# A change to a kernel

A Trainium2 kernel in raw Bass. Each change is traced through the code before it is run; then its result is given, and at the end why.

## The inputs

The reference program's inputs, by name, type and shape:

~~~text
x: float32 [32, 64, 1024]
itok_B_0_15: int32 [32]
condB_coeff: float32 [32]
mask_Bx4096x4096_ik1: int32 [32, 1024, 1024]
L0_cond_weights: float32 [16, 64, 64]
L0_cond2_W: float32 [1024, 1024]
L0_cond2_b: float32 [1024]
L0_ffn_w_int: int8 [1024, 1024]
L0_ffn_w_scale: float32 []
L0_ffn_bias: float32 [1024]
~~~

## The kernel

This version passes the check below. Parts that the changes do not touch are left out, as marked.

~~~python
from contextlib import ExitStack
import numpy as np
import concourse.bass as bass
from concourse import mybir
F32 = mybir.dt.float32
F32R = mybir.dt.float32r
BF16 = mybir.dt.bfloat16
I32 = mybir.dt.int32
I8 = mybir.dt.int8
U32 = mybir.dt.uint32
ALU = mybir.AluOpType
ACT = mybir.ActivationFunctionType
AX = mybir.AxisListType
P = 128
B, C, L = 32, 64, 1024
PAIRS = B * C // P
LAST = PAIRS - 1
HALF = L // 2
KC = L // P
QT = L // 4
TAU = QT + 2
TOPK = 6
NCOND = 16
MAGIC = 12582912.0
STEPS = 2 * KC
CHUNKS = PAIRS * STEPS
R = 12
LEAD = 2
X1_KEPT = PAIRS - 2
W1_CHUNK = CHUNKS - 12
W1_SLOT = W1_CHUNK % R
GAP = 104.0
KEEP = 0.8
DVE_STEPS = (1, 3, 4, 12, 13, 15)
def screen_tables():
    t = np.arange(QT) + 0.5
    k = 2 * np.arange(QT) + 1
    w = 2 * np.pi / L
    fwd = np.cos(w * np.outer(t, k)).reshape(2, P, QT).transpose(1, 0, 2).reshape(P, 2 * QT)
    inv = np.zeros((P, 2, TAU))
    inv[:, :, :QT + 1] = (2 / L * np.cos(w * np.outer(k, np.arange(QT + 1)))).reshape(2, P, QT + 1).transpose(1, 0, 2)
    return (np.ascontiguousarray(fwd, dtype=np.float32), inv.reshape(P, 2 * TAU).astype(np.float32),
            np.eye(P, dtype=np.float32))
def wait(eng, sem, value):
    if value > 0:
        eng.wait_ge(sem, value)
def by_dve(t):
    return (t - LEAD) % STEPS in DVE_STEPS
def dve_signs(t):
    return sum(by_dve(u) for u in range(t + 1))
def act_signs(t):
    return sum(not by_dve(u) for u in range(t + 1))
def rows_of(b):
    return slice(C * b, C * b + C)
def adaln_attn_ffn(nc, x_in, itok, coeff, mask, cond_w, w2t, b2, wqt, w_scale, bias, t_fwd, t_inv, t_eye, out):
    x_rows = x_in.rearrange("(n a) c t -> n (a c) t", a=2)
    out_rows = out.rearrange("(n a) c t -> n (a c) t", a=2)
    mask_units = mask.rearrange("b (u p k) o -> (b u) p k o", k=2, p=P)
    x1_dram = nc.dram_tensor("x1_scratch", (X1_KEPT, P, L), F32, kind="Internal").ap()
    with ExitStack() as ctx:
        place = {}
        def sb(name, shape, dt):
            place[name] = -(-nc.sbuf_base // 32) * 32
            return ctx.enter_context(nc.sbuf_tensor(name, shape, dt))
        def over(earlier, name, shape, dt, skip=0):
            return nc.alloc_sbuf_tensor_at(name, shape, dt, offset=place[earlier] + skip)
        def ps(name, shape):
            return ctx.enter_context(nc.psum_tensor(name, shape, F32))
        def sem(name):
            return ctx.enter_context(nc.semaphore(name))
        w_hi, w_lo = sb("w_hi", [P, KC, L], F32R), sb("w_lo", [P, KC, L], F32R)
        w_raw = over("w_lo", "w_raw", [P, KC, L], F32)
        h2t = sb("h2t", [P, PAIRS, KC, P], F32)
        ring = sb("ring", [P, R, L], F32R)
        ring_i = over("ring", "ring_i", [P, R, L], I32)
        xs = [sb(f"xs{q}", [P, KC, 4, C], F32R) for q in range(2)]
        xw = sb("xw", [P, KC, P], F32R)
# ... lines 78 to 80 left out
        eye = sb("eye", [P, P], F32)
        cond = [sb(f"cond{q}", [P, P], F32) for q in range(2)]
        coef = sb("coef", [P, B], F32)
# ... lines 84 to 98 left out
        prob = sb("prob", [P, 8], F32)
        lag = sb("lag", [P, 8], U32)
        part_sum = sb("part_sum", [P, 2], F32)
        bit_u = over("odd", "bit_u", [P, 10, 8], U32)
        bit, bit_not = (over("odd", name, [P, 10, 8], F32, at) for name, at in (("bit", 320), ("bit_not", 640)))
        spare = [over(f"xs{q}", f"spare{q}", [P, 2, L], F32) for q in range(2)]
        amax_cols = sb("amax_cols", [P, PAIRS + 1], F32)
        wsc, magic = sb("wsc", [P, 1], F32), sb("magic", [P, 1], F32)
        amax, amax_all, zero, rest, quot, xsc, inv_scale, both32 = (
            over("odd", name, [P, 1], F32, 32 * i) for i, name in enumerate(
                ["amax", "amax_all", "zero", "rest", "quot", "xsc", "inv_scale", "both32"]))
        both = over("odd", "both", [P, 1], BF16, 32 * 8)
        fwd_in = over("h2t", "fwd_in", [P, 2 * QT], F32, 15 * 4 * L)
        inv_in = over("h2t", "inv_in", [P, 2 * TAU], F32, 14 * 4 * L)
        x_pair2 = over("h2t", "x_pair2", [P, L], F32, 13 * 4 * L)
        warm = over("h2t", "warm", [P, HALF], BF16, 12 * 4 * L)
        w_words = [over("y", "w_words0", [P, KC // 2, L // 4], I32),
                   over("ring", "w_words1", [P, KC // 2, L // 4], I32, W1_SLOT * 4 * L)]
        w_bf_a = over("xs0", "w_bf_a", [P, KC // 2, L], BF16)
        w_bf_b = over("ring", "w_bf_b", [P, KC // 2, L], BF16, 6 * 4 * L)
        rnd = over("ring", "rnd", [P, 2, L], F32, 8 * 4 * L)
        q8 = over("ring", "q8", [P, 2, KC, P], BF16)
        acc = over("ring", "acc", [P, 2, L], BF16, 4 * L)
        scaled = over("ring", "scaled", [P, 2, L], BF16, 2 * 4 * L)
        back = over("w_hi", "back", [P, PAIRS, L], F32)
        dif = [ps(f"dif{q}", [P, 2, HALF]) for q in range(2)]
        lin = ps("lin", [P, 2, HALF])
        ab = ps("ab", [P, 2, HALF])
        prod = [dif[0], dif[1], lin, ab]
        def quarters(bank):
            return ab[:, bank, :].rearrange("p (k r) -> p k r", k=4)
        def w_bf(k):
            return w_bf_a[:, k, :] if k < KC // 2 else w_bf_b[:, k - KC // 2, :]
        def w_i8(k):
            return w_words[k // (KC // 2)][:].bitcast(I8)[:, k % (KC // 2), :]
        def x_of(pair):
            return x_pair2 if pair == 2 else x[pair % 2]
        def h2_of(pair):
            return h2t[:, pair].rearrange("p k r -> p (k r)")
        def x1_of(pair):
            return x[pair - X1_KEPT][:] if pair >= X1_KEPT else back[:, pair, :]
        tok_in, fwd_land, inv_land, eye_in, const_in, bias_in = map(
            sem, ["tok_in", "fwd_land", "inv_land", "eye_in", "const_in", "bias_in"])
# ... lines 142 to 146 left out
        wq_in, scale_in = [sem("wq_in0"), sem("wq_in1")], sem("scale_in")
        x1_back = [sem(f"x1_back{i}") for i in range(X1_KEPT)]
        stored = [sem(f"stored{i}") for i in range(4)]
        y_mm, dt_mm, f_mm, corr_mm, flag_mm, xt_mm, ht_mm = map(
            sem, ["y_mm", "dt_mm", "f_mm", "corr_mm", "flag_mm", "xt_mm", "ht_mm"])
        sign_used, lin_first, lin_mm = map(sem, ["sign_used", "lin_first", "lin_mm"])
        mm_done, last_mm = sem("mm_done"), sem("last_mm")
        y_sb, dt_sb, sq_sb, exp_sb, xt_hi_sb, xw_sb, act_sign, dif_sb, w_hi_sb = map(
            sem, ["y_sb", "dt_sb", "sq_sb", "exp_sb", "xt_hi_sb", "xw_sb", "act_sign", "dif_sb", "w_hi_sb"])
        last_part_sb, wq_act, first_rnd, rnd_sb, acc_sb, last_acc = map(
            sem, ["last_part_sb", "wq_act", "first_rnd", "rnd_sb", "acc_sb", "last_acc"])
        y_half = sem("y_half")
        warm_sb, odd_sb, fold_sb, other_sb, gap_sb, clear_sb, flag_sb, top_sb, x1_sb, xb_sb, general = map(
            sem, ["warm_sb", "odd_sb", "fold_sb", "other_sb", "gap_sb", "clear_sb", "flag_sb", "top_sb", "x1_sb",
                  "xb_sb", "general"])
        xt_lo_sb, dve_sign, s_sb, h2_sb, ht_sb, amax_sb, w_lo_sb = map(
            sem, ["xt_lo_sb", "dve_sign", "s_sb", "h2_sb", "ht_sb", "amax_sb", "w_lo_sb"])
        last_sum_sb, last_h2_sb, wq_dve, amax_row_sb, sc_sb, scales = map(
            sem, ["last_sum_sb", "last_h2_sb", "wq_dve", "amax_row_sb", "sc_sb", "scales"])
        first_low, first_q, low_sb, q_sb, scaled_sb, res_sb, last_scaled, last_res = map(
            sem, ["first_low", "first_q", "low_sb", "q_sb", "scaled_sb", "res_sb", "last_scaled", "last_res"])
        pool_const, table_sb, amax_all_sb = map(sem, ["pool_const", "table_sb", "amax_all_sb"])
        block = ctx.enter_context(nc.Block())
        @block.sync
        def _(sp):
            def load_mask(u):
                wait(sp, sign_used, 2 * u + 2 - R)
                i = 2 * u % R
                sp.dma_start(ring_i[:, i:i + 2, :], mask_units[u]).then_inc(mask_in[u % (R // 2)], 16)
            def load_cond(pair, b):
                v = sp.value_load(tok[0:1, 2 * pair + b:2 * pair + b + 1], min_val=0, max_val=NCOND - 1)
                if b == 0:
                    wait(sp, y_mm, pair - 1)
                sp.dma_start(cond[pair % 2][rows_of(b), rows_of(b)], cond_w[v]).then_inc(cond_in[pair % 2], 16)
            def load_w(k):
                sp.dma_start(w_raw[:, k, :], w2t[:, k, :]).then_inc(w_in[k], 16)
            sp.dma_start(tok[:], itok.rearrange("(a n) -> a n", a=1)).then_inc(tok_in, 16)
            load_mask(0)
            sp.wait_ge(tok_in, 16)
            sp.wait_ge(pool_const, 2)
            for pair in range(2):
                load_cond(pair, 0)
# ... lines 189 to 197 left out
            load_w(3)
            sp.dma_start(bias_row[:], bias.rearrange("(a n) -> a n", a=1).broadcast_to([P, L])).then_inc(bias_in, 16)
            load_w(4)
            load_mask(4)
# ... lines 202 to 204 left out
            load_w(7)
            sp.dma_start(wsc[:], w_scale.rearrange("(a n) -> a n", a=1).broadcast_to([P, 1])).then_inc(scale_in, 16)
            for p in range(PAIRS):
                n, m = p + 1, p + 2
                for s in range(STEPS):
# ... lines 210 to 216 left out
                    if s == 11 and p == PAIRS - 2:
                        sp.wait_ge(x1_sb, PAIRS)
                        sp.dma_start(w_words[0][:], wqt[:, 0:KC // 2, :]).then_inc(wq_in[0], 16)
                    if s == 5 and p == LAST:
                        sp.wait_ge(sign_used, W1_CHUNK + 1)
                        sp.dma_start(w_words[1][:], wqt[:, KC // 2:KC, :]).then_inc(wq_in[1], 16)
            sp.wait_ge(lin_mm, PAIRS)
            sp.wait_ge(x1_stored[0], 16 * (X1_KEPT // 2))
            sp.wait_ge(x1_stored[1], 16 * (X1_KEPT // 2))
            for pair in range(X1_KEPT):
                sp.dma_start(back[:, pair, :], x1_dram[pair]).then_inc(x1_back[pair], 16)
            for pair in range(PAIRS - 1):
                sp.wait_ge(res_sb, pair + 1)
                sp.dma_start(out_rows[pair], x1_of(pair)).then_inc(stored[pair % 4], 16)
            for i in range(2):
                cols = slice(i * HALF, (i + 1) * HALF)
                sp.wait_ge(last_res, i + 1)
                sp.dma_start(out_rows[LAST][:, cols], x1_of(LAST)[:, cols]).then_inc(stored[3], 16)
            for i in range(4):
                sp.wait_ge(stored[i], 16 * (PAIRS // 4 + (i == 3)))
        @block.tensor
        def _(pe):
            def keep_warm(count, dst, data):
                for _ in range(count):
                    pe.matmul(dst, data[:, 0:P], data, start=True, stop=True)
            def cond_y(m, dst=ab):
                pe.wait_ge(x_in_s[m % 2], 16 * (m // 2 + 1))
                pe.wait_ge(cond_in[m % 2], 32 * (m // 2 + 1))
                if m > 1:
                    pe.wait_ge(xt_hi_sb, 2 * m)
                    pe.wait_ge(xt_lo_sb, 2 * m)
                for i in range(2):
                    mm = pe.matmul(dst[:, i, :], cond[m % 2][:], x_of(m)[:, i * HALF:(i + 1) * HALF], start=True, stop=True)
                mm.then_inc(y_mm, 1)
# ... lines 251 to 263 left out
            def odd_correlation(n):
                pe.wait_ge(sq_sb, n + 1)
                for j in range(2):
                    mm = pe.matmul(ab[:, 0, 0:TAU], power_t[:, j, :], inv[:, j, :], start=(j == 0), stop=(j == 1))
                mm.then_inc(corr_mm, 1)
            def count_clear(n):
                pe.wait_ge(clear_sb, n + 1)
                pe.matmul(ab[0:1, 0, 0:1], clear[:], ones[:], start=True, stop=True).then_inc(flag_mm, 1)
            def transpose_x1(n):
                pe.wait_ge(x1_sb, n + 1)
                if n > 0:
                    wait(pe, ht_sb, 2 * (n - 1))
                for half in range(2):
                    for c in range(4):
                        k = 4 * half + c
                        mm = pe.transpose(quarters(half)[:, c, :], x_of(n)[:, 2 * P * (k // 2) + k % 2:2 * P * (k // 2 + 1):2], eye[:])
                    mm.then_inc(xt_mm, 1)
# ... lines 281 to 286 left out
            def difference(p, s):
# ... lines 288 to 299 left out
                for i in range(2):
                    mm = pe.matmul(dif[par][:, i, :], lhs, ring[:, t % R, i * HALF:(i + 1) * HALF],
                                   start=(c == 0), stop=(c == KC - 1))
                mm.then_inc(sign_used, 1)
            def linear(p, h):
                k, i = h // 2, h % 2
                if h == 0:
                    wait(pe, h2_sb, p)
                if h % 8 == 0:
                    pe.wait_ge(xw_sb, 2 * p + h // 8 + 1)
                if p == 0 and i == 0:
                    pe.wait_ge(w_hi_sb, k + 1)
                    pe.wait_ge(w_lo_sb, k + 1)
                if h == 0 and p == 0:
                    pe.wait_ge(y_sb, 2)
                lo = xs[p % 2][:, k, 1:3, :].rearrange("p a r -> p (a r)")
                cols = slice(i * HALF, (i + 1) * HALF)
                pe.matmul(lin[:, i, :], xw[:, k, :], w_hi[:, k, cols], start=(k == 0), stop=False)
                pe.matmul(lin[:, i, :], xw[:, k, :], w_lo[:, k, cols], start=False, stop=False)
                mm = pe.matmul(lin[:, i, :], lo, w_hi[:, k, cols], start=False, stop=(k == KC - 1))
                if h == 7:
                    mm.then_inc(lin_first, 1)
                if h == 15:
                    mm.then_inc(lin_mm, 1)
            def halves_at(p, s):
                if p == LAST:
                    return {4: [0], 5: [1, 2], 6: [3], 7: [4, 5], 8: [6], 9: [7, 8], 10: [9], 11: [10, 11], 12: [12],
                            13: [13, 14], 14: [15]}.get(s, [])
                if p == LAST - 1:
                    return {5: [0, 1], 6: [2], 7: [3, 4], 8: [5], 9: [6, 7], 10: [8], 11: [9, 10], 12: [11],
                            13: [12, 13], 14: [14], 15: [15]}.get(s, [])
                return [s - 5] if s >= 5 else []
            def linear_at(p, s):
                if s < 4 and 0 < p < LAST:
                    for h in ([11], [12], [13], [14, 15])[s]:
                        linear(p - 1, h)
                for h in halves_at(p, s):
                    linear(p, h)
            pe.wait_ge(warm_sb, 1)
            keep_warm(16, dif[1][:, 0, :], warm[:])
            cond_y(0)
            keep_warm(8, dif[1][:, 0, :], warm[:])
            pe.wait_ge(table_sb, 2)
            fold_transposed(0)
            keep_warm(3, dif[1][:, 0, :], warm[:])
            pe.wait_ge(table_sb, 3)
            spectrum(0)
            keep_warm(3, dif[1][:, 0, :], warm[:])
            pe.wait_ge(table_sb, 4)
            odd_correlation(0)
            keep_warm(4, dif[1][:, 0, :], warm[:])
# ... lines 351 to 355 left out
            for p in range(PAIRS):
                o, n, m = p - 1, p + 1, p + 2
                for s in range(STEPS):
# ... lines 359 to 372 left out
                    if s == 8 and o >= 0:
                        pe.wait_ge(ht_sb, 2 * o + 1)
                        transpose_h2(o, 1, 1)
                    if s == 11 and n < PAIRS:
                        transpose_x1(n)
                    if s == 14 and m < PAIRS:
                        cond_y(m)
            table = inv[:].rearrange("p a t -> p (a t)")[:, 0:HALF]
            pe.wait_ge(s_sb, B - 1)
            keep_warm(12, dif[0][:, 0, :], table)
            pe.wait_ge(ht_sb, 2 * LAST)
            for half in range(2):
                pe.wait_ge(last_h2_sb, half + 1)
                for c in range(4):
                    k = 4 * half + c
                    mm = pe.transpose(quarters(half)[:, c, :], h2t[:, LAST, k, :], eye[:])
                mm.then_inc(ht_mm, 1)
            keep_warm(32, dif[0][:, 0, :], table)
            pe.wait_ge(wq_dve, 5)
            pe.wait_ge(wq_act, 3)
            for pair in range(PAIRS):
                dst, b = prod[pair % 4], pair % 2
                if pair == 0:
                    for k in range(KC):
                        pe.wait_ge(q_sb if k >= KC // 2 else first_q, 1)
                        for i in range(2):
                            mm = pe.matmul(dst[:, i, :], q8[:, b, k, :], w_bf(k)[:, i * HALF:(i + 1) * HALF],
                                           start=(k == 0), stop=(k == KC - 1))
                    mm.then_inc(mm_done, 1)
                    continue
                pe.wait_ge(q_sb, pair + 1)
                wait(pe, acc_sb, pair - 3)
                for i in range(2):
                    for k in range(KC):
                        mm = pe.matmul(dst[:, i, :], q8[:, b, k, :], w_bf(k)[:, i * HALF:(i + 1) * HALF],
                                       start=(k == 0), stop=(k == KC - 1))
                    if pair == LAST:
                        mm.then_inc(last_mm, 1)
                if pair < LAST:
                    mm.then_inc(mm_done, 1)
        @block.scalar
        def _(act):
            def evac_y(m, src=ab):
                act.wait_ge(y_mm, m + 1)
                wait(act, x1_sb, m)
                nc.scalar.activation(y[:].rearrange("p (n c) -> p n c", n=2), src[:], ACT.Copy).then_inc(y_sb, 1)
            def evac_folded(n):
                act.wait_ge(dt_mm, n + 1)
                wait(act, f_mm, n)
                nc.scalar.activation(folded_t[:], quarters(0)[:, 0:2, :], ACT.Copy).then_inc(dt_sb, 1)
            def squares(n):
                act.wait_ge(f_mm, n + 1)
                wait(act, corr_mm, n)
                nc.scalar.activation(power_t[:], quarters(1)[:, 0:2, :], ACT.Square).then_inc(sq_sb, 1)
            def exponentials(n):
                act.wait_ge(top_sb, n + 1)
                nc.scalar.activation(expo[:, 0:TOPK], top[:, 0:TOPK], ACT.Exp, bias=neg_top[:, 0:1],
                                     accum_out=exp_sum[:, 0:1]).then_inc(exp_sb, 1)
# ... lines 431 to 437 left out
            def side_by_side(p, half):
                if half == 0:
                    wait(act, lin_first, p)
                else:
                    wait(act, lin_mm, p)
                ks = slice(4 * half, 4 * half + 4)
                act.wait_ge(xt_hi_sb, 2 * p + half + 1)
                nc.scalar.activation(xw[:, ks, :].rearrange("p k (a r) -> p k a r", a=2), xs[p % 2][:, ks, 0:4:3, :],
                                     ACT.Copy).then_inc(xw_sb, 1)
            def convert(t):
                if t < CHUNKS and not by_dve(t):
                    act.wait_ge(mask_in[t // 2 % (R // 2)], 16 * (t // R + 1))
                    nc.scalar.activation(ring[:, t % R, :], ring_i[:, t % R, :], ACT.Copy, scale=2.0, bias=-1.0)\
                        .then_inc(act_sign, 1)
            def scaled_other_part(b):
                act.wait_ge(sign_used, KC * b + KC)
                r, other_rows = rows_of(b % 2), rows_of(1 - b % 2)
                nc.scalar.activation(h2_of(b // 2)[r, :].rearrange("p (n c) -> p n c", n=2), dif[b % 2][other_rows],
                                     ACT.Copy, scale=coef[other_rows, b:b + 1]).then_inc(dif_sb, 1)
            def weights_high(k):
                act.wait_ge(w_in[k], 16)
                nc.scalar.activation(w_hi[:, k, :], w_raw[:, k, :], ACT.Copy).then_inc(w_hi_sb, 1)
            def integer_weights(k):
                act.wait_ge(wq_in[k // (KC // 2)], 16)
                nc.scalar.activation(w_bf(k), w_i8(k), ACT.Copy).then_inc(wq_act, 1)
            def load_x(pair):
                if pair > 2:
                    act.wait_ge(x1_stored[pair % 2], 16 * (pair // 2))
                act.dma_start(x_of(pair)[:], x_rows[pair]).then_inc(x_in_s[pair % 2], 16)
            def store_x1(n):
                act.wait_ge(xb_sb, n + 1)
                act.dma_start(x1_dram[n], x_of(n)[:]).then_inc(x1_stored[n % 2], 16)
            load_x(0)
            act.dma_start(eye[:], t_eye).then_inc(eye_in, 16)
            act.dma_start(fwd_in[:], t_fwd).then_inc(fwd_land, 16)
            act.dma_start(inv_in[:], t_inv).then_inc(inv_land, 16)
            load_x(1)
            act.wait_ge(y_mm, 1)
            nc.scalar.activation(y[:, HALF:L], ab[:, 1, :], ACT.Copy).then_inc(y_half, 1)
            act.wait_ge(odd_sb, 1)
            nc.scalar.activation(y[:, 0:HALF], ab[:, 0, :], ACT.Copy).then_inc(y_sb, 1)
            evac_folded(0)
            squares(0)
# ... lines 481 to 486 left out
            weights_high(1)
            weights_high(2)
            act.wait_ge(const_in, 32)
            for p in range(PAIRS):
                o, n, m = p - 1, p + 1, p + 2
                for s in range(STEPS):
                    if s == 0 and o >= 0:
                        scaled_other_part(2 * p - 1)
                    if s == 1:
                        side_by_side(p, 0)
                    if s == 3 and n < PAIRS:
                        evac_folded(n)
                    if s == 4:
                        side_by_side(p, 1)
                    if s == 5 and n < PAIRS:
                        squares(n)
                    if s == 10 and n < PAIRS:
                        exponentials(n)
                    if s == 12 and n < PAIRS:
# ... lines 506 to 509 left out
                        evac_y(m)
                    if s == 15 and n < X1_KEPT:
                        store_x1(n)
                    if s == 7 and p == 0:
                        store_x1(0)
                    convert(STEPS * p + s + LEAD)
                    if s == 9:
                        scaled_other_part(2 * p)
                    if p == 0 and s in (2, 3, 4, 6, 8):
                        weights_high({2: 3, 3: 4, 4: 5, 6: 6, 8: 7}[s])
                    if p == LAST and s in (11, 12, 13):
                        act.wait_ge(sign_used, CHUNKS - STEPS + 8)
                        integer_weights({11: 5, 12: 6, 13: 7}[s])
            act.wait_ge(sign_used, CHUNKS)
            act.wait_ge(ht_mm, 2 * LAST)
            for i in range(2):
                nc.scalar.activation(h2_of(LAST)[C:P, i * HALF:(i + 1) * HALF], dif[1][0:C, i, :], ACT.Copy,
                                     scale=coef[0:C, B - 1:B]).then_inc(last_part_sb, 1)
            act.wait_ge(scales, 1)
            def round_h2(pair):
                wait(act, q_sb, pair - 1)
                src = h2t[:, pair].rearrange("p k r -> p (k r)")
                parts = [(slice(0, HALF), first_rnd), (slice(HALF, L), rnd_sb)] if pair == 0 else [(slice(0, L), rnd_sb)]
                for cols, done in parts:
                    nc.scalar.activation(rnd[:, pair % 2, cols], src[:, cols], ACT.Identity, bias=magic[:, 0:1],
                                         scale=inv_scale[:, 0:1]).then_inc(done, 1)
            def evac(pair):
                act.wait_ge(mm_done, pair + 1)
                wait(act, scaled_sb, pair - 1)
                nc.scalar.activation(acc[:, pair % 2, :].rearrange("p (n c) -> p n c", n=2), prod[pair % 4][:],
                                     ACT.Copy).then_inc(acc_sb, 1)
            for pair in range(PAIRS):
                round_h2(pair)
# ... lines 543 to 546 left out
            for i in range(2):
                act.wait_ge(last_mm, i + 1)
                nc.scalar.activation(acc[:, 1, i * HALF:(i + 1) * HALF], prod[LAST % 4][:, i, :], ACT.Copy)\
                    .then_inc(last_acc, 1)
        @block.vector
        def _(dve):
            def folds(m):
                wait(dve, dt_mm, m)
                if m == 0:
                    dve.wait_ge(y_half, 1)
                    first, last = ab[:, 0, :], y[:, HALF:L]
                else:
                    dve.wait_ge(y_sb, m + 1)
                    first, last = y[:, 0:HALF], y[:, HALF:L]
                nc.vector.tensor_tensor(odd[:], first, last, ALU.subtract).then_inc(odd_sb, 1)
                dve.wait_ge(odd_sb, m + 1)
                first, last = odd[:, 0:QT], odd[:, HALF - 1:QT - 1:-1]
                nc.vector.tensor_tensor(fold[:], first, last, ALU.subtract).then_inc(fold_sb, 1)
# ... lines 565 to 577 left out
                def step(ins):
                    done[0] += 1
                    ins.then_inc(general, 1)
                    return done[0]
                def again():
                    dve.sem_clear(general)
                    done[0] = 0
# ... lines 585 to 663 left out
            def add_bias(n):
                if n == 0:
                    dve.wait_ge(bias_in, 16)
                dve.wait_ge(xt_mm, 2 * n + 2)
                nc.vector.tensor_tensor(x_of(n)[:], x_of(n)[:], bias_row[:], ALU.add).then_inc(xb_sb, 1)
            def convert(t):
                if t < CHUNKS and by_dve(t):
                    dve.wait_ge(mask_in[t // 2 % (R // 2)], 16 * (t // R + 1))
                    nc.vector.tensor_scalar(ring[:, t % R, :], ring_i[:, t % R, :], 2.0, -1.0, ALU.mult, ALU.add)\
                        .then_inc(dve_sign, 1)
            def both_parts(b):
                dve.wait_ge(dif_sb, b + 1)
                r = rows_of(b % 2)
                part = h2_of(b // 2)[r, :].rearrange("p (n c) -> p n c", n=2)
                nc.vector.scalar_tensor_tensor(out=part, in0=dif[b % 2][r], scalar=coef[r, b:b + 1], in1=part,
                                               op0=ALU.mult, op1=ALU.add).then_inc(s_sb, 1)
            def add_linear(o):
                dve.wait_ge(s_sb, 2 * o + 2)
                dve.wait_ge(lin_mm, o + 1)
                rows = h2_of(o).rearrange("p (n c) -> p n c", n=2)
                nc.vector.tensor_tensor(rows, lin[:], rows, ALU.add).then_inc(h2_sb, 1)
            def evac_h2(o, half, bank):
                dve.wait_ge(ht_mm, 2 * o + half + 1)
                ks = slice(4 * half, 4 * half + 4)
                nc.vector.tensor_tensor(h2t[:, o, ks, :], quarters(bank),
                                        bias2[:, ks].unsqueeze(2).broadcast_to([P, 4, P]), ALU.add).then_inc(ht_sb, 1)
            def abs_max(o):
                dve.wait_ge(ht_sb, 2 * o + 2)
                nc.vector.tensor_reduce(amax_cols[:, o:o + 1], h2t[:, o].rearrange("p k r -> p (k r)"), AX.X,
                                        ALU.max, apply_absolute_value=True).then_inc(amax_sb, 1)
            def weights_low(k):
                dve.wait_ge(w_hi_sb, k + 1)
                nc.vector.tensor_tensor(w_lo[:, k, :], w_raw[:, k, :], w_hi[:, k, :].bitcast(F32), ALU.subtract)\
                    .then_inc(w_lo_sb, 1)
            def integer_weights(k):
                dve.wait_ge(wq_in[k // (KC // 2)], 16)
                nc.vector.tensor_copy(w_bf(k), w_i8(k)).then_inc(wq_dve, 1)
            nc.vector.memset(warm[:], 1.0).then_inc(warm_sb, 1)
            nc.vector.memset(top[:], 0.0)
# ... lines 703 to 707 left out
            xt_low(0)
            folds(1)
            weights_low(0)
            weights_low(1)
            weights_low(2)
            dve.wait_ge(const_in, 32)
            for p in range(PAIRS):
                o, n, m = p - 1, p + 1, p + 2
                for s in range(STEPS):
                    if p == 0 and s == 5:
                        add_bias(0)
                    if s == 0 and o >= 0:
                        both_parts(2 * p - 1)
                    if s == (0 if p == LAST else 4) and o >= 0:
                        add_linear(o)
                    convert(STEPS * p + s + LEAD)
                    if p == 0 and s in (2, 3, 4, 6, 8):
                        weights_low({2: 3, 3: 4, 4: 5, 6: 6, 8: 7}[s])
                    if s == 7 and n < PAIRS:
                        screen(n)
                    if s == 7 and o >= 0:
                        evac_h2(o, 0, 1)
                    if s == 8 and n < PAIRS:
# ... lines 731 to 737 left out
                    if s == 12 and n < PAIRS:
                        xt_low(n)
                    if s == 13 and n < PAIRS:
                        add_bias(n)
                    if s == 15 and m < PAIRS:
                        folds(m)
                    if p == LAST and s in (5, 6, 11, 12, 14):
                        if s >= 11:
                            dve.wait_ge(sign_used, CHUNKS - STEPS + 8)
                        integer_weights({5: 0, 6: 1, 11: 2, 12: 3, 14: 4}[s])
            dve.wait_ge(lin_mm, PAIRS)
            for i in range(2):
                cols = slice(i * HALF, (i + 1) * HALF)
                dve.wait_ge(last_part_sb, i + 1)
                nc.vector.scalar_tensor_tensor(out=h2_of(LAST)[C:P, cols], in0=dif[1][C:P, i, :], scalar=coef[C:P, B - 1:B],
                                               in1=h2_of(LAST)[C:P, cols], op0=ALU.mult, op1=ALU.add).then_inc(last_sum_sb, 1)
                dve.wait_ge(last_sum_sb, i + 1)
                nc.vector.tensor_tensor(h2_of(LAST)[:, cols], lin[:, i, :], h2_of(LAST)[:, cols], ALU.add).then_inc(last_h2_sb, 1)
            for half in range(2):
                evac_h2(LAST, half, half)
                dve.wait_ge(ht_sb, 2 * LAST + half + 1)
                nc.vector.tensor_reduce(amax_cols[:, LAST + half:LAST + half + 1],
                                        h2t[:, LAST, 4 * half:4 * half + 4, :].rearrange("p k r -> p (k r)"), AX.X,
                                        ALU.max, apply_absolute_value=True).then_inc(amax_sb, 1)
            dve.wait_ge(amax_sb, PAIRS + 1)
            nc.vector.tensor_reduce(amax[:], amax_cols[:], AX.X, ALU.max).then_inc(amax_row_sb, 1)
            dve.wait_ge(amax_all_sb, 1)
            nc.vector.tensor_scalar(zero[:], amax_all[:], 0.0, None, ALU.is_equal)
            nc.vector.tensor_scalar(quot[:], amax_all[:], 1.0 / 127.0, None, ALU.mult).then_inc(sc_sb, 1)
            dve.wait_ge(sc_sb, 1)
            nc.vector.scalar_tensor_tensor(out=rest[:], in0=quot[:], scalar=-128.0, in1=amax_all[:],
                                           op0=ALU.mult, op1=ALU.add).then_inc(sc_sb, 1)
            dve.wait_ge(sc_sb, 2)
            nc.vector.tensor_tensor(rest[:], rest[:], quot[:], ALU.add).then_inc(sc_sb, 1)
            dve.wait_ge(sc_sb, 3)
            nc.vector.scalar_tensor_tensor(out=quot[:], in0=rest[:], scalar=1.0 / 127.0, in1=quot[:],
                                           op0=ALU.mult, op1=ALU.add).then_inc(sc_sb, 1)
            dve.wait_ge(sc_sb, 4)
            nc.vector.tensor_tensor(xsc[:], quot[:], zero[:], ALU.add).then_inc(sc_sb, 1)
            dve.wait_ge(sc_sb, 5)
            nc.vector.reciprocal(inv_scale[:], xsc[:]).then_inc(scales, 1)
            dve.wait_ge(scale_in, 16)
            nc.vector.tensor_tensor(both[:], xsc[:], wsc[:], ALU.mult).then_inc(sc_sb, 1)
            dve.wait_ge(sc_sb, 6)
            nc.vector.tensor_copy(both32[:], both[:]).then_inc(sc_sb, 1)
            dve.wait_ge(sc_sb, 7)
            def quantize(pair):
                b = pair % 2
# ... lines 786 to 818 left out
            for i in range(2):
                cols = slice(i * HALF, (i + 1) * HALF)
                dve.wait_ge(last_acc, i + 1)
                nc.vector.tensor_scalar(scaled[:, 1, cols], acc[:, 1, cols], both32[:, 0:1], None, ALU.mult)\
                    .then_inc(last_scaled, 1)
                dve.wait_ge(last_scaled, i + 1)
                nc.vector.tensor_tensor(x[1][:, cols], scaled[:, 1, cols], x[1][:, cols], ALU.add).then_inc(last_res, 1)
        @block.gpsimd
        def _(pool):
            for q in range(2):
                nc.gpsimd.memset(cond[q][:], 0.0).then_inc(pool_const, 1)
            nc.gpsimd.memset(magic[:], MAGIC)
            nc.gpsimd.memset(ones[:], 1.0).then_inc(table_sb, 1)
            pool.wait_ge(eye_in, 16)
            nc.gpsimd.tensor_copy(eye16[:], eye[:]).then_inc(table_sb, 1)
            pool.wait_ge(fwd_land, 16)
            nc.gpsimd.tensor_copy(fwd[:].rearrange("p k o -> p (k o)"), fwd_in[:]).then_inc(table_sb, 1)
            pool.wait_ge(inv_land, 16)
            nc.gpsimd.tensor_copy(inv[:].rearrange("p k o -> p (k o)"), inv_in[:]).then_inc(table_sb, 1)
            pool.wait_ge(amax_row_sb, 1)
            nc.gpsimd.partition_all_reduce(amax_all[:], amax[:], P, bass.bass_isa.ReduceOp.max).then_inc(amax_all_sb, 1)
def kernel(x, itok_B_0_15, condB_coeff, mask_Bx4096x4096_ik1, L0_cond_weights, L0_cond2_W, L0_cond2_b,
           L0_ffn_w_int, L0_ffn_w_scale, L0_ffn_bias):
    import concourse.bacc as bacc
    from concourse.bass_utils import run_bass_kernel_spmd as run
    fwd, inv, eye = screen_tables()
    def rows_to_partitions(a):
        return np.ascontiguousarray(a.reshape(KC, P, L).transpose(1, 0, 2))
    def row_pairs_to_partitions(a):
        return np.ascontiguousarray(a.reshape(KC // 2, P, 2, L).transpose(1, 0, 2, 3).reshape(P, KC, L))
    arrays = {
        "x": np.ascontiguousarray(x),
        "itok": np.ascontiguousarray(itok_B_0_15),
        "coeff": np.ascontiguousarray(condB_coeff),
        "mask": np.ascontiguousarray(mask_Bx4096x4096_ik1),
        "cond_w": np.ascontiguousarray(L0_cond_weights),
        "w2t": row_pairs_to_partitions(np.asarray(L0_cond2_W).T),
        "b2": np.ascontiguousarray(np.asarray(L0_cond2_b).reshape(KC, P).T),
        "wqt": rows_to_partitions(np.asarray(L0_ffn_w_int).T).view(np.int32),
        "w_scale": np.ascontiguousarray(np.asarray(L0_ffn_w_scale).reshape(1)),
        "bias": np.ascontiguousarray(L0_ffn_bias),
        "t_fwd": fwd, "t_inv": inv, "t_eye": eye,
    }
    nc = bacc.Bacc("TRN2", target_bir_lowering=False, num_devices=1, dynamic_dma_scratch_size=1024)
    args = [nc.dram_tensor(f"in_{k}", a.shape, mybir.dt.from_np(a.dtype), kind="ExternalInput").ap()
            for k, a in arrays.items()]
    out = nc.dram_tensor("out", (B, C, L), F32, kind="ExternalOutput").ap()
    adaln_attn_ffn(nc, *args, out)
    r = run(nc, [{f"in_{k}": a for k, a in arrays.items()}], core_ids=[0])
    return r.results[0]["out"]
~~~

## The check

Each version is built for the chip and then run in the instruction-level simulator with its race detector on. The run must end, and the outputs must be finite and agree with the reference within bounds. A version can fail by a data race, a semaphore race, a deadlock, NaN or inf, wrong values, a read of memory that it has not written, or a refusal by the build. The simulator fills memory that was never written with NaN and refuses most reads of bytes that still belong to an earlier tile. The race detector takes semaphore waits and drains, with what follows from them, as order. Queue order serves between TensorE's matmuls and transposes, except in the row-tile case below; on another engine it does not order a compute instruction's write after an earlier compute instruction's read, whatever the distance. It also counts as data races, when nothing orders them, two engines on one PSUM bank and 32-partition quadrant, reads included; two matmuls from different row tiles of one tiling mode into one bank and quadrant; and two Pool instructions in which different Q7 cores both read or both write the same 16 partitions, the cores being counted from each operand's start partition. A wait on an engine's compute instruction covers its earlier compute instructions. Most reads of SBUF or PSUM bytes last written under another tensor's name are refused, padding included.

## Change 1, to the kernel above

~~~diff
--- before.py
+++ after.py
@@ -31,6 +31,7 @@
 W1_SLOT = W1_CHUNK % R
 GAP = 104.0
 KEEP = 0.8
+LEFT = (5,) * 9 + (4, 3, 2, 1, 0, 0)
 DVE_STEPS = (1, 3, 4, 12, 13, 15)
 def screen_tables():
     t = np.arange(QT) + 0.5
@@ -50,6 +51,21 @@
     return sum(by_dve(u) for u in range(t + 1))
 def act_signs(t):
     return sum(not by_dve(u) for u in range(t + 1))
+def linear_halves(p, s):
+    left = LEFT[p - 1] if p > 0 else 0
+    found = []
+    if s < 4 and left:
+        before = range(2 * KC - left, 2 * KC)
+        found = [(p - 1, h) for h in ((11,), (12,), (13,), (14, 15))[s]] if left == 5 else [(p - 1, h) for h in before if h == 12 + s]
+    first = 3 if p > 0 and left == 0 else 5
+    count, steps = 2 * KC - LEFT[p], range(first, STEPS)
+    double = [u for u in (5, 7, 9, 10, 12) if u >= first][:count - len(steps)]
+    done = sum(1 + (u in double) for u in steps if u < s)
+    if s >= first:
+        found += [(p, h) for h in range(done, done + 1 + (s in double))]
+    return found
+LAST_HALVES = {1: (0,), 2: (1,), 3: (2, 3), 4: (4,), 5: (5, 6), 6: (7,), 7: (8, 9), 8: (10,), 9: (11, 12), 10: (13,),
+               11: (14, 15)}
 def rows_of(b):
     return slice(C * b, C * b + C)
 def adaln_attn_ffn(nc, x_in, itok, coeff, mask, cond_w, w2t, b2, wqt, w_scale, bias, t_fwd, t_inv, t_eye, out):
@@ -102,13 +118,14 @@
         bit_u = over("odd", "bit_u", [P, 10, 8], U32)
         bit, bit_not = (over("odd", name, [P, 10, 8], F32, at) for name, at in (("bit", 320), ("bit_not", 640)))
         spare = [over(f"xs{q}", f"spare{q}", [P, 2, L], F32) for q in range(2)]
-        amax_cols = sb("amax_cols", [P, PAIRS + 1], F32)
+        amax_cols = sb("amax_cols", [P, PAIRS + 2], F32)
+        both_rows = sb("both_rows", [P, C], F32)
         wsc, magic = sb("wsc", [P, 1], F32), sb("magic", [P, 1], F32)
         amax, amax_all, zero, rest, quot, xsc, inv_scale, both32 = (
             over("odd", name, [P, 1], F32, 32 * i) for i, name in enumerate(
                 ["amax", "amax_all", "zero", "rest", "quot", "xsc", "inv_scale", "both32"]))
         both = over("odd", "both", [P, 1], BF16, 32 * 8)
-        fwd_in = over("h2t", "fwd_in", [P, 2 * QT], F32, 15 * 4 * L)
+        fwd_in = over("h2t", "fwd_in", [P, 2 * QT], F32, 11 * 4 * L)
         inv_in = over("h2t", "inv_in", [P, 2 * TAU], F32, 14 * 4 * L)
         x_pair2 = over("h2t", "x_pair2", [P, L], F32, 13 * 4 * L)
         warm = over("h2t", "warm", [P, HALF], BF16, 12 * 4 * L)
@@ -120,6 +137,7 @@
         q8 = over("ring", "q8", [P, 2, KC, P], BF16)
         acc = over("ring", "acc", [P, 2, L], BF16, 4 * L)
         scaled = over("ring", "scaled", [P, 2, L], BF16, 2 * 4 * L)
+        last_dif = over("ring", "last_dif", [P, L], F32, (W1_SLOT + 1) * 4 * L)
         back = over("w_hi", "back", [P, PAIRS, L], F32)
         dif = [ps(f"dif{q}", [P, 2, HALF]) for q in range(2)]
         lin = ps("lin", [P, 2, HALF])
@@ -150,22 +168,22 @@
         y_mm, dt_mm, f_mm, corr_mm, flag_mm, xt_mm, ht_mm = map(
             sem, ["y_mm", "dt_mm", "f_mm", "corr_mm", "flag_mm", "xt_mm", "ht_mm"])
         sign_used, lin_first, lin_mm = map(sem, ["sign_used", "lin_first", "lin_mm"])
-        mm_done, last_mm = sem("mm_done"), sem("last_mm")
+        last_lin, last_t, mm_done, last_mm = map(sem, ["last_lin", "last_t", "mm_done", "last_mm"])
         y_sb, dt_sb, sq_sb, exp_sb, xt_hi_sb, xw_sb, act_sign, dif_sb, w_hi_sb = map(
             sem, ["y_sb", "dt_sb", "sq_sb", "exp_sb", "xt_hi_sb", "xw_sb", "act_sign", "dif_sb", "w_hi_sb"])
-        last_part_sb, wq_act, first_rnd, rnd_sb, acc_sb, last_acc = map(
-            sem, ["last_part_sb", "wq_act", "first_rnd", "rnd_sb", "acc_sb", "last_acc"])
+        last_dif0_sb, wq_act, first_rnd, rnd_sb, acc_sb, last_acc = map(
+            sem, ["last_dif0_sb", "wq_act", "first_rnd", "rnd_sb", "acc_sb", "last_acc"])
         y_half = sem("y_half")
         warm_sb, odd_sb, fold_sb, other_sb, gap_sb, clear_sb, flag_sb, top_sb, x1_sb, xb_sb, general = map(
             sem, ["warm_sb", "odd_sb", "fold_sb", "other_sb", "gap_sb", "clear_sb", "flag_sb", "top_sb", "x1_sb",
                   "xb_sb", "general"])
         xt_lo_sb, dve_sign, s_sb, h2_sb, ht_sb, amax_sb, w_lo_sb = map(
             sem, ["xt_lo_sb", "dve_sign", "s_sb", "h2_sb", "ht_sb", "amax_sb", "w_lo_sb"])
-        last_sum_sb, last_h2_sb, wq_dve, amax_row_sb, sc_sb, scales = map(
-            sem, ["last_sum_sb", "last_h2_sb", "wq_dve", "amax_row_sb", "sc_sb", "scales"])
+        rows_sb, before_last_sb, last_dif1_sb, wq_dve, amax_row_sb, sc_sb, scales = map(
+            sem, ["rows_sb", "before_last_sb", "last_dif1_sb", "wq_dve", "amax_row_sb", "sc_sb", "scales"])
         first_low, first_q, low_sb, q_sb, scaled_sb, res_sb, last_scaled, last_res = map(
             sem, ["first_low", "first_q", "low_sb", "q_sb", "scaled_sb", "res_sb", "last_scaled", "last_res"])
-        pool_const, table_sb, amax_all_sb = map(sem, ["pool_const", "table_sb", "amax_all_sb"])
+        pool_const, table_sb, zero_rows, amax_all_sb = map(sem, ["pool_const", "table_sb", "zero_rows", "amax_all_sb"])
         block = ctx.enter_context(nc.Block())
         @block.sync
         def _(sp):
@@ -220,7 +238,7 @@
                     if s == 5 and p == LAST:
                         sp.wait_ge(sign_used, W1_CHUNK + 1)
                         sp.dma_start(w_words[1][:], wqt[:, KC // 2:KC, :]).then_inc(wq_in[1], 16)
-            sp.wait_ge(lin_mm, PAIRS)
+            sp.wait_ge(last_lin, 2)
             sp.wait_ge(x1_stored[0], 16 * (X1_KEPT // 2))
             sp.wait_ge(x1_stored[1], 16 * (X1_KEPT // 2))
             for pair in range(X1_KEPT):
@@ -321,20 +339,27 @@
                     mm.then_inc(lin_first, 1)
                 if h == 15:
                     mm.then_inc(lin_mm, 1)
-            def halves_at(p, s):
+            def last_linear(h):
+                i, k = h // KC, h % KC
+                if h == 0 or h == KC // 2:
+                    pe.wait_ge(xw_sb, 2 * LAST + h // 4 + 1)
+                if h == KC:
+                    pe.wait_ge(h2_sb, LAST)
+                dst = (ab[:, 0, :], lin[:, 1, :])[i]
+                lo = xs[LAST % 2][:, k, 1:3, :].rearrange("p a r -> p (a r)")
+                cols = slice(i * HALF, (i + 1) * HALF)
+                pe.matmul(dst, xw[:, k, :], w_hi[:, k, cols], start=(k == 0), stop=False)
+                pe.matmul(dst, xw[:, k, :], w_lo[:, k, cols], start=False, stop=False)
+                mm = pe.matmul(dst, lo, w_hi[:, k, cols], start=False, stop=(k == KC - 1))
+                if k == KC - 1:
+                    mm.then_inc(last_lin, 1)
+            def linear_at(p, s):
                 if p == LAST:
-                    return {4: [0], 5: [1, 2], 6: [3], 7: [4, 5], 8: [6], 9: [7, 8], 10: [9], 11: [10, 11], 12: [12],
-                            13: [13, 14], 14: [15]}.get(s, [])
-                if p == LAST - 1:
-                    return {5: [0, 1], 6: [2], 7: [3, 4], 8: [5], 9: [6, 7], 10: [8], 11: [9, 10], 12: [11],
-                            13: [12, 13], 14: [14], 15: [15]}.get(s, [])
-                return [s - 5] if s >= 5 else []
-            def linear_at(p, s):
-                if s < 4 and 0 < p < LAST:
-                    for h in ([11], [12], [13], [14, 15])[s]:
-                        linear(p - 1, h)
-                for h in halves_at(p, s):
-                    linear(p, h)
+                    for h in LAST_HALVES.get(s, ()):
+                        last_linear(h)
+                else:
+                    for pair, h in linear_halves(p, s):
+                        linear(pair, h)
             pe.wait_ge(warm_sb, 1)
             keep_warm(16, dif[1][:, 0, :], warm[:])
             cond_y(0)
@@ -377,19 +402,26 @@
                         transpose_x1(n)
                     if s == 14 and m < PAIRS:
                         cond_y(m)
+                    if s == 13 and p == LAST:
+                        pe.wait_ge(before_last_sb, 2)
+                        pe.wait_ge(ht_sb, 2 * LAST)
+                        for half in range(2):
+                            for c in range(4):
+                                mm = pe.transpose(quarters(half)[:, c, :], h2t[:, LAST, 4 * half + c, :], eye[:])
+                            mm.then_inc(ht_mm, 1)
             table = inv[:].rearrange("p a t -> p (a t)")[:, 0:HALF]
             pe.wait_ge(s_sb, B - 1)
-            keep_warm(12, dif[0][:, 0, :], table)
-            pe.wait_ge(ht_sb, 2 * LAST)
-            for half in range(2):
-                pe.wait_ge(last_h2_sb, half + 1)
-                for c in range(4):
-                    k = 4 * half + c
-                    mm = pe.transpose(quarters(half)[:, c, :], h2t[:, LAST, k, :], eye[:])
-                mm.then_inc(ht_mm, 1)
-            keep_warm(32, dif[0][:, 0, :], table)
-            pe.wait_ge(wq_dve, 5)
-            pe.wait_ge(wq_act, 3)
+            keep_warm(2, dif[0][:, 0, :], table)
+            pe.wait_ge(rows_sb, 2)
+            for half, there in enumerate([last_dif0_sb, last_dif1_sb]):
+                pe.wait_ge(there, 1)
+                for k in range(4 * half, 4 * half + 4):
+                    mm = pe.matmul(lin[:, 0, k * C:(k + 1) * C], last_dif[:, k * P:(k + 1) * P], both_rows[:],
+                                   start=True, stop=True)
+                mm.then_inc(last_t, 1)
+            keep_warm(20, dif[0][:, 0, :], table)
+            pe.wait_ge(wq_dve, 3)
+            pe.wait_ge(wq_act, 5)
             for pair in range(PAIRS):
                 dst, b = prod[pair % 4], pair % 2
                 if pair == 0:
@@ -490,13 +522,13 @@
             for p in range(PAIRS):
                 o, n, m = p - 1, p + 1, p + 2
                 for s in range(STEPS):
-                    if s == 0 and o >= 0:
+                    if s == 0 and 0 <= o < LAST - 1:
                         scaled_other_part(2 * p - 1)
-                    if s == 1:
+                    if s == 1 and p < LAST:
                         side_by_side(p, 0)
                     if s == 3 and n < PAIRS:
                         evac_folded(n)
-                    if s == 4:
+                    if s == 4 and p < LAST:
                         side_by_side(p, 1)
                     if s == 5 and n < PAIRS:
                         squares(n)
@@ -513,18 +545,22 @@
                     if s == 7 and p == 0:
                         store_x1(0)
                     convert(STEPS * p + s + LEAD)
+                    if s == 0 and p == LAST:
+                        side_by_side(p, 0)
+                        scaled_other_part(2 * p - 1)
+                    if s == 2 and p == LAST:
+                        side_by_side(p, 1)
                     if s == 9:
                         scaled_other_part(2 * p)
                     if p == 0 and s in (2, 3, 4, 6, 8):
                         weights_high({2: 3, 3: 4, 4: 5, 6: 6, 8: 7}[s])
-                    if p == LAST and s in (11, 12, 13):
+                    if p == LAST and s in (12, 13, 14):
                         act.wait_ge(sign_used, CHUNKS - STEPS + 8)
-                        integer_weights({11: 5, 12: 6, 13: 7}[s])
+                        integer_weights(s - 9)
             act.wait_ge(sign_used, CHUNKS)
-            act.wait_ge(ht_mm, 2 * LAST)
-            for i in range(2):
-                nc.scalar.activation(h2_of(LAST)[C:P, i * HALF:(i + 1) * HALF], dif[1][0:C, i, :], ACT.Copy,
-                                     scale=coef[0:C, B - 1:B]).then_inc(last_part_sb, 1)
+            nc.scalar.activation(last_dif[:, 0:HALF], dif[1][:, 0, :], ACT.Copy).then_inc(last_dif0_sb, 1)
+            integer_weights(6)
+            integer_weights(7)
             act.wait_ge(scales, 1)
             def round_h2(pair):
                 wait(act, q_sb, pair - 1)
@@ -691,6 +727,17 @@
                 dve.wait_ge(ht_sb, 2 * o + 2)
                 nc.vector.tensor_reduce(amax_cols[:, o:o + 1], h2t[:, o].rearrange("p k r -> p (k r)"), AX.X,
                                         ALU.max, apply_absolute_value=True).then_inc(amax_sb, 1)
+            def abs_max_of(part, column):
+                nc.vector.tensor_reduce(amax_cols[:, column:column + 1], part, AX.XY, ALU.max,
+                                        apply_absolute_value=True).then_inc(amax_sb, 1)
+            def add_last_linear(i):
+                dve.wait_ge(last_lin, i + 1)
+                dve.wait_ge(s_sb, B - 1)
+                dve.wait_ge(zero_rows, 1)
+                cols = slice(i * HALF, (i + 1) * HALF)
+                part = (ab[:, 0, :], lin[:, 1, :])[i]
+                nc.vector.tensor_tensor(h2_of(LAST)[:, cols], part, h2_of(LAST)[:, cols], ALU.add)\
+                    .then_inc(before_last_sb, 1)
             def weights_low(k):
                 dve.wait_ge(w_hi_sb, k + 1)
                 nc.vector.tensor_tensor(w_lo[:, k, :], w_raw[:, k, :], w_hi[:, k, :].bitcast(F32), ALU.subtract)\
@@ -711,16 +758,22 @@
             weights_low(1)
             weights_low(2)
             dve.wait_ge(const_in, 32)
+            dve.wait_ge(eye_in, 16)
+            nc.vector.tensor_tensor(both_rows[:], eye[:, 0:C], eye[:, C:P], ALU.add).then_inc(rows_sb, 1)
+            dve.wait_ge(rows_sb, 1)
+            nc.vector.tensor_scalar(both_rows[:], both_rows[:], coef[:, B - 1:B], None, ALU.mult).then_inc(rows_sb, 1)
             for p in range(PAIRS):
                 o, n, m = p - 1, p + 1, p + 2
                 for s in range(STEPS):
                     if p == 0 and s == 5:
                         add_bias(0)
-                    if s == 0 and o >= 0:
+                    if s == 0 and 0 <= o < LAST - 1:
                         both_parts(2 * p - 1)
-                    if s == (0 if p == LAST else 4) and o >= 0:
+                    if s == (4 if p < LAST - 1 else 2) and o >= 0:
                         add_linear(o)
                     convert(STEPS * p + s + LEAD)
+                    if s == 1 and p == LAST:
+                        both_parts(2 * p - 1)
                     if p == 0 and s in (2, 3, 4, 6, 8):
                         weights_low({2: 3, 3: 4, 4: 5, 6: 6, 8: 7}[s])
                     if s == 7 and n < PAIRS:
@@ -741,25 +794,26 @@
                         add_bias(n)
                     if s == 15 and m < PAIRS:
                         folds(m)
-                    if p == LAST and s in (5, 6, 11, 12, 14):
-                        if s >= 11:
-                            dve.wait_ge(sign_used, CHUNKS - STEPS + 8)
-                        integer_weights({5: 0, 6: 1, 11: 2, 12: 3, 14: 4}[s])
-            dve.wait_ge(lin_mm, PAIRS)
-            for i in range(2):
-                cols = slice(i * HALF, (i + 1) * HALF)
-                dve.wait_ge(last_part_sb, i + 1)
-                nc.vector.scalar_tensor_tensor(out=h2_of(LAST)[C:P, cols], in0=dif[1][C:P, i, :], scalar=coef[C:P, B - 1:B],
-                                               in1=h2_of(LAST)[C:P, cols], op0=ALU.mult, op1=ALU.add).then_inc(last_sum_sb, 1)
-                dve.wait_ge(last_sum_sb, i + 1)
-                nc.vector.tensor_tensor(h2_of(LAST)[:, cols], lin[:, i, :], h2_of(LAST)[:, cols], ALU.add).then_inc(last_h2_sb, 1)
+                    if p == LAST and s in (5, 6, 8):
+                        integer_weights({5: 0, 6: 1, 8: 2}[s])
+                    if p == LAST and s in (11, 12):
+                        add_last_linear(s - 11)
             for half in range(2):
                 evac_h2(LAST, half, half)
-                dve.wait_ge(ht_sb, 2 * LAST + half + 1)
-                nc.vector.tensor_reduce(amax_cols[:, LAST + half:LAST + half + 1],
-                                        h2t[:, LAST, 4 * half:4 * half + 4, :].rearrange("p k r -> p (k r)"), AX.X,
-                                        ALU.max, apply_absolute_value=True).then_inc(amax_sb, 1)
-            dve.wait_ge(amax_sb, PAIRS + 1)
+            dve.wait_ge(ht_sb, 2 * LAST + 2)
+            abs_max_of(h2t[:, LAST, :, 0:C], LAST)
+            dve.wait_ge(sign_used, CHUNKS)
+            nc.vector.tensor_copy(last_dif[:, HALF:L], dif[1][:, 1, :]).then_inc(last_dif1_sb, 1)
+            rows = lin[:, 0, :].rearrange("p (k r) -> p k r", k=KC)
+            for half in range(2):
+                ks = slice(4 * half, 4 * half + 4)
+                dve.wait_ge(last_t, half + 1)
+                nc.vector.tensor_tensor(h2t[:, LAST, ks, C:P], rows[:, ks, :], h2t[:, LAST, ks, C:P], ALU.add)\
+                    .then_inc(ht_sb, 1)
+            for half in range(2):
+                dve.wait_ge(ht_sb, 2 * LAST + half + 3)
+                abs_max_of(h2t[:, LAST, 4 * half:4 * half + 4, C:P], PAIRS + half)
+            dve.wait_ge(amax_sb, PAIRS + 2)
             nc.vector.tensor_reduce(amax[:], amax_cols[:], AX.X, ALU.max).then_inc(amax_row_sb, 1)
             dve.wait_ge(amax_all_sb, 1)
             nc.vector.tensor_scalar(zero[:], amax_all[:], 0.0, None, ALU.is_equal)
@@ -835,6 +889,8 @@
             nc.gpsimd.tensor_copy(fwd[:].rearrange("p k o -> p (k o)"), fwd_in[:]).then_inc(table_sb, 1)
             pool.wait_ge(inv_land, 16)
             nc.gpsimd.tensor_copy(inv[:].rearrange("p k o -> p (k o)"), inv_in[:]).then_inc(table_sb, 1)
+            pool.wait_ge(table_sb, 4)
+            nc.gpsimd.memset(h2_of(LAST)[C:P, :], 0.0).then_inc(zero_rows, 1)
             pool.wait_ge(amax_row_sb, 1)
             nc.gpsimd.partition_all_reduce(amax_all[:], amax[:], P, bass.bass_isa.ReduceOp.max).then_inc(amax_all_sb, 1)
 def kernel(x, itok_B_0_15, condB_coeff, mask_Bx4096x4096_ik1, L0_cond_weights, L0_cond2_W, L0_cond2_b,
~~~

### Trace

1. Hunks in order.
 - `LEFT`, `linear_halves` and `LAST_HALVES` set a new schedule for the linear matmuls.
 - `amax_cols` grows to 18 columns; `both_rows` [128, 64] F32 is new; `fwd_in` moves from h2t slot 15 to slot 11.
 - `last_dif` [128, 1024] F32 is laid over ring slot 5.
 - New semaphores: `last_lin`, `last_t`, `last_dif0_sb`, `rows_sb`, `before_last_sb`, `last_dif1_sb`, `zero_rows`. Gone: `last_part_sb`, `last_sum_sb`, `last_h2_sb`.
 - SP waits on `last_lin` 2 instead of `lin_mm` 16.
 - PE: `last_linear` writes `ab[:, 0]` and `lin[:, 1]`; transposes of h2 row 15 move to s = 13; eight small matmuls go to `lin[:, 0]`.
 - ACT: `side_by_side`, `scaled_other_part` and integer weights are reordered; it copies `dif[1][:, 0]` to `last_dif`.
 - DVE: it builds `both_rows`, moves `both_parts(29)` and `add_linear`, and adds `add_last_linear`, the copy of `dif[1][:, 1]`, two adds from `lin[:, 0]` and three maxima.
 - Pool: it zeroes rows 64–127 of h2 slot 15.

2. Does `linear_halves` give each half once? p = 0: 11 steps, no doubles, h 0..10. p = 1: s 0..3 give 11, 12, 13, 14 and 15 of pair 0. p = 9: count 12, double [5], h 0..11. p = 10: `h == 12 + s` gives 12..15 of pair 9, then 13 halves of its own. p = 13: pair 12's h 15 at s = 3, then 16 halves with five doubles. p = 14: first = 3, 13 steps, doubles 5, 7 and 9, total 16. Every count closes.

3. Do the waits at p = 14 still progress? `linear(14, 0)` at s = 3 waits `h2_sb` 14. `add_linear(13)` runs on DVE at s = 2, after `both_parts(27)` at s = 0, and waits `lin_mm` 14, which pair 13 reaches within p = 13. It also waits `xw_sb` 29 from ACT's s = 1. No cycle.

4. p = 15, first steps. ACT at s = 0 fills xw half 0 after `lin_first` 15, then produces `dif_sb` 30. DVE's `both_parts(29)` comes at s = 1 and `add_linear(14)` at s = 2, with `s_sb` 30. PE's `last_linear(8)` at s = 7 waits `h2_sb` 15, so the old `lin` is read before `lin[:, 1]` is overwritten. `last_linear(0)` waits `xw_sb` 31. The `xs` low part and the DVE reads of `ab` bank 0 by `xt_low(15)` depend on waits in `difference`, partly left out; they are not judged here.

5. Does `ab` bank 0 meet another user during p = 15? `evac_h2(o, 0, 1)` and `transpose_h2(o, 1, 1)` use bank 1, and the n and m work is off because n = 16. Besides `last_linear`, its reader `add_last_linear(0)` and the transposes at s = 13, the printed lines show no other bank 0 user during p = 15.

6. `LAST_HALVES` covers 0..15, ending at s = 11. `last_lin` reaches 1 after h 7 and 2 after h 15. `add_last_linear(0)` and `(1)` at s = 11 and 12 wait 1 and 2, plus `s_sb` 31 and `zero_rows`. PE at s = 13 waits `before_last_sb` 2 and `ht_sb` 30 before transposing. The transposes of half 1 write `ab` bank 1 while DVE may read bank 0: separate banks. DVE then writes h2t k 0..3 while PE reads k 4..7: disjoint bytes.

7. Is the zeroed region written by others? `fwd_in` now takes slot 11, 2048 bytes; `warm` is slot 12, `inv_in` slot 14. Slot 15 is free for the memset. `scaled_other_part(30)` writes rows 0–63 only. DVE reads rows 64–127 after `zero_rows`. This closes.

8. `last_dif` in slot 5: the last chunk there is 245 (245 % 12 = 5), and both writers wait `sign_used` 256. `w_words1` is slot 4 and `w_bf_b` slots 6 and 7, whose last chunks 246 and 247 are covered by the wait for 248. ACT reads `dif[1]` bank 0 and DVE bank 1, which are different banks. `both_rows` folds eye halves times `coef[:, 31]`, so the product is the transposed sum of the two scaled halves; the mathematics agrees.

9. Who touches `lin[:, 0, :]` at the tail? `lin` is [P, 2, 512] F32, so `lin[:, 0, :]` is exactly one 2 KiB bank. PE half 0 writes k 0..3, columns 0..255; half 1 writes k 4..7, columns 256..511. Both lie in one bank, on all four quadrants.

10. Is the DVE read of half 0 ordered with PE's writes of half 1? PE: `pe.wait_ge(there, 1)` with `last_dif0_sb`, four matmuls, `last_t` = 1; then `last_dif1_sb` ≥ 1 and four more matmuls, `last_t` = 2. DVE: copy with `.then_inc(last_dif1_sb, 1)`, then `dve.wait_ge(last_t, half + 1)`, that is 1, then the add reading `rows[:, 0:4, :]`. PE's second group waits only for the copy, which precedes the add. The add waits only for the first group. Neither waits for the other.

11. Might another wait join them? `ht_sb` 33, raised by that add, is awaited only by DVE's own maxima. `rows_sb` was met long before. PE's next waits (`wq_dve`, `wq_act`, `first_q`) follow all eight matmuls. So PE writes `lin` bank 0 while DVE may read it. The PSUM page of the Trainium skill says that a TensorE write and a VectorE read on one bank × quadrant collide even at disjoint columns, and that guarding must be by bank. The check counts this as a data race.

12. Remaining places. `wq_dve` 3 and `wq_act` 5 match k 0..2 and 3..7. `integer_weights(0)` overwrites xs0 after `dif_sb` 30, which implies `sign_used` 240, and after `lin_mm` 15. `amax_sb` reaches 15 + 3 = 18 = `PAIRS + 2`, and 18 columns are filled. `back` over w_hi and w_lo is loaded after `last_lin` 2, the last weight read. The growth in SBUF is about 256 bytes plus padding; the total cannot be formed.

13. Forecast: no cycle, illegal operand or wrong count appears. The unordered pair of step 10 holds on every schedule: the second four matmuls into `lin[:, 0, :]` against DVE's first add from the same bank. A data race by PSUM bank conflict is expected first.

Verdict before the run: it fails with a data race (chance of passing: 4 in 100).

### Result

The version failed with a data race.

~~~text
PsumBankConflict: PSUM bank conflict (core 0): DVE READ(lin) and the earlier PE WRITE(lin) both use PSUM bank 4, partitions 0-31, and nothing orders them: the earlier instruction is PE instruction #1766 and engine DVE is only synchronized with PE instructions through #1762.
Prior Instruction I-3256 :  PE Matmult out=[dt.float32@lin_set+448:[[1024, 128], [1, 64]]] in=[dt.float32@both_rows_set:[[64, 128], [1, 64]], dt.float32@last_dif_77_set+896:[[1024, 128], [1, 128]]] start_tensor_calc=True stop_tensor_calc=True tile_size=(128, 128) tile_position=(0, 0)  update:S[last_t]++1
Current Instruction I-8654 : DVE TensorTensor wait:S[last_t]>=1 out=[dt.float32@h2t_set+15424:[[16384, 128], [128, 4], [1, 64]]] in=[dt.float32@lin_set:[[1024, 128], [1, 256]], dt.float32@h2t_set+15424:[[16384, 128], [128, 4], [1, 64]]] op=AluOpType.add  update:S[ht_sb]++1
~~~

## Trying a fix

Steps 9 to 11 found it: PE instruction #1766 ends the second group of four matmuls, while DVE's `last_t` wait covers only #1762, the first, and both use `lin` bank 4. A repair must separate banks; moving half 1 to `lin[:, 1, :]` keeps the overlap.

~~~diff
--- before.py
+++ after.py
@@ -417,5 +417,5 @@
                 pe.wait_ge(there, 1)
                 for k in range(4 * half, 4 * half + 4):
-                    mm = pe.matmul(lin[:, 0, k * C:(k + 1) * C], last_dif[:, k * P:(k + 1) * P], both_rows[:],
+                    mm = pe.matmul(lin[:, half, k % 4 * C:(k % 4 + 1) * C], last_dif[:, k * P:(k + 1) * P], both_rows[:],
                                    start=True, stop=True)
                 mm.then_inc(last_t, 1)
@@ -805,9 +805,9 @@
             dve.wait_ge(sign_used, CHUNKS)
             nc.vector.tensor_copy(last_dif[:, HALF:L], dif[1][:, 1, :]).then_inc(last_dif1_sb, 1)
-            rows = lin[:, 0, :].rearrange("p (k r) -> p k r", k=KC)
+            rows = lin[:, :, 0:4 * C].rearrange("p h (k r) -> p h k r", k=4)
             for half in range(2):
                 ks = slice(4 * half, 4 * half + 4)
                 dve.wait_ge(last_t, half + 1)
-                nc.vector.tensor_tensor(h2t[:, LAST, ks, C:P], rows[:, ks, :], h2t[:, LAST, ks, C:P], ALU.add)\
+                nc.vector.tensor_tensor(h2t[:, LAST, ks, C:P], rows[:, half], h2t[:, LAST, ks, C:P], ALU.add)\
                     .then_inc(ht_sb, 1)
             for half in range(2):
~~~

Each add now reads a bank that the other group of matmuls never writes. Bank 1 of `lin` is free: its last reader is `add_last_linear(1)`, and PE has waited for `before_last_sb` 2. Pair 2's product comes after `q_sb` 3, hence after both adds. No count or space changes. What remains is a fault later in the tail that this race hid, or the four-dimensional view, which indexing reduces to three; both look unlikely. Chance of passing: 90 in 100.

The patched version passed the check.

The run confirms that the race on `lin` is gone and that no later fault was hidden behind it; the patched version was not run on a chip. The patch cures the fault: each half has its own bank, and the overlap and the new schedule stay. "must separate banks" is too strong: ordering the second group against the first add, for example by a DVE wait for `last_t` 2, would also serve.

## Why change 1 failed

The deciding rule is the bank × quadrant rule of the Trainium skill's PSUM page: a TensorE write and a VectorE read that share a bank and a quadrant need an order between them, and disjoint columns do not help. Before the change, the tail's two halves were transposed into `quarters(0)` and `quarters(1)`, which are two banks of `ab`, and `lin` was read only after `lin_mm` 16. On a chip, when two such accesses meet in time, `PSUM_COLLISION` is raised and the reads can be wrong, so the fault is real there too; this version was not run on a chip.

The trace in hindsight. Steps 9 to 11 decided it and hold. Recounted: the halves for p = 0, 9, 10, 13 and 14, slot 5's last chunk 245, `amax_sb` 18, `ht_sb` 33, `wq_dve` 3 and `wq_act` 5. Step 4 left the `xs` low part and the `xt_low(15)` reads of `ab` bank 0 to lines left out, step 5 spoke only for printed lines, and step 12 formed no space total. The patched version keeps the new schedule, the moved `fwd_in`, the zeroed rows and the transposes at s = 13, so for the checker those doubts are settled. The trace named no second fault.

To carry over. When a change splits a tail into halves so that TensorE writes one half while VectorE reads the other, check that the halves share no PSUM bank and quadrant, or that the second group of matmuls and the first read are ordered by a wait; disjoint columns of one bank are not enough. The same holds for any two of TensorE, VectorE and ScalarE, reads included.
